# A change to a kernel

A Trainium2 kernel in raw Bass for eight cores. Each change is traced through the code before it is run; then its result is given, and at the end why.

## The inputs

From the reference program:

~~~python
kernel_name = 'mk_seq_postln_d1_jaxref_1024_c2f0b5'
def setup_inputs(seed: int = 0):
    np.random.seed(seed)
    _w = jnp.asarray
    def _L0_attn_setup():
        import jax, jax.numpy as jnp
        import numpy as np
        import math
        D = 1024
        key = jax.random.key(seed)
        ks = jax.random.split(key, 5)
        B, S = (4, 2048)
        scale = 1.0 / math.sqrt(D)
        x = jax.random.normal(ks[0], (B, S, D), dtype=jnp.float32)
        W_qkv = jax.random.normal(ks[1], (D, 3 * D), dtype=jnp.float32) * scale
        b_qkv = jax.random.normal(ks[2], (3 * D,), dtype=jnp.float32) * 0.01
        W_out = jax.random.normal(ks[3], (D, D), dtype=jnp.float32) * scale
        b_out = jax.random.normal(ks[4], (D,), dtype=jnp.float32) * 0.01
        return {'x': x, 'W_qkv': W_qkv, 'b_qkv': b_qkv, 'W_out': W_out, 'b_out': b_out}
    _L0_attn_in = _L0_attn_setup()
    def _L0_ffn_setup():
        import jax, jax.numpy as jnp
        import numpy as np
        DM, NE, ES, ESZ = (1024, 16, 4, 64)
        BATCH, SEQ = (8, 2048)
        key = jax.random.key(seed)
        k = jax.random.split(key, 5)
        scale = 0.02
        return {'x': jax.random.normal(k[0], (BATCH, SEQ, DM), dtype=jnp.float32), 'controller': jax.random.normal(k[1], (DM, NE, ES), dtype=jnp.float32) * scale, 'f1': jax.random.normal(k[2], (DM, NE, ES, ESZ), dtype=jnp.float32) * scale, 'f2': jax.random.normal(k[3], (NE, ES, ESZ, DM), dtype=jnp.float32) * scale, 'bias': jax.random.normal(k[4], (NE, ES, ESZ), dtype=jnp.float32) * scale}
    _L0_ffn_in = _L0_ffn_setup()
    _d = {
        "L0_attn_x": _L0_attn_in["x"],
        "L0_attn_W_qkv": _L0_attn_in["W_qkv"],
        "L0_attn_b_qkv": _L0_attn_in["b_qkv"],
        "L0_attn_W_out": _L0_attn_in["W_out"],
        "L0_attn_b_out": _L0_attn_in["b_out"],
        "L0_ffn_controller": _L0_ffn_in["controller"],
        "L0_ffn_f1": _L0_ffn_in["f1"],
        "L0_ffn_f2": _L0_ffn_in["f2"],
        "L0_ffn_bias": _L0_ffn_in["bias"],
    }
    _x0 = _d["L0_attn_x"]
    _d["L0_attn_x"] = jax.random.normal(jax.random.fold_in(jax.random.key(seed), 1), (8, 4096, 1024), dtype=_x0.dtype)
    del _x0
    return _d
~~~

## The kernel

This version passes the check below.

~~~python
import numpy as np
import ml_dtypes
from contextlib import ExitStack
import concourse.bass as bass
import concourse.mybir as mybir
from concourse.bass_utils import run_bass_kernel_spmd
F32 = mybir.dt.float32
BF16 = mybir.dt.bfloat16
AF = mybir.ActivationFunctionType
ALU = mybir.AluOpType
AX = mybir.AxisListType
S = 4096
D = 1024
NC = 8
ES = 64
FW = 64
G = S // 16
NT = S // 128
NH = 2 * NT
SCALE = 1.0 / 32.0
class Line:
    def __init__(self, sem):
        self.sem = sem
        self.n = 0
        self.ops = []
        self.passed = {}
    def wait(self, *tokens):
        for t in tokens:
            if t is not None and t[1] > self.passed.get(t[0], 0):
                self.passed[t[0]] = t[1]
                self.ops.append(("wait", t[0], t[1]))
    def do(self, fn):
        self.ops.append(("do", fn, None))
    def mark(self, fn):
        self.n += 1
        self.ops.append(("mark", fn, self.sem))
        return (self.sem, self.n)
def build_nc():
    nc = bass.Bass("TRN2", target_bir_lowering=False)
    def din(name, shape, dt=F32):
        return nc.dram_tensor(name, shape, dt, kind="ExternalInput").ap()
    x_d = din("x", [S, D])
    xt_d = din("xt", [D, S])
    wqt_d = din("wqt", [D, D])
    wkt_d = din("wkt", [D, D])
    wvt_d = din("wvt", [D, D])
    wo_d = din("wo", [D, D])
    bcol_d = din("bcol", [128, 24])
    bout_d = din("bout_t", [128, D])
    ctrl_d = din("ctrl", [128, NC * 128])
    f1_d = din("f1", [32 * 128, 1024])
    f2_d = din("f2", [ES * FW, D])
    fbias_d = din("fbias_t", [128, 32])
    tie_d = din("tie", [128, 136])
    glmask_d = din("glmask", [128, 8])
    ident_d = din("ident", [128, 128], BF16)
    y_d = nc.dram_tensor("y", [S, D], F32, kind="ExternalOutput").ap()
    hsp_d = nc.dram_tensor("hsp", [S, D], BF16, kind="Internal").ap()
    f1b_d = nc.dram_tensor("f1b", [32 * 128, 1024], BF16, kind="Internal").ap()
    f2b_d = nc.dram_tensor("f2b", [ES * FW, D], BF16, kind="Internal").ap()
    stack = ExitStack()
    def sb(name, shape, dt):
        return stack.enter_context(nc.sbuf_tensor(name, shape, dt))
    A = sb("arenaA", [128, 32768], BF16)
    B = sb("xT", [128, 32768], BF16)
    V = sb("vw", [128, 32768], BF16)
    WC = sb("wcrow", [128, 1024], F32)
    PC = sb("permC", [128, S], BF16)
    CB = sb("ctrlb", [128, NC * 128], BF16)
    IDT = sb("identb", [128, 128], BF16)
    FBT = sb("fbias", [128, 32], F32)
    GLM = sb("glm", [128, 8], F32)
    BC = sb("bcols", [128, 24], F32)
    BCB = sb("bcolsb", [128, 24], BF16)
    UB = sb("ubias", [128, 8], F32)
    SM = sb("small", [128, 64], F32)
    BN = sb("bnbuf", [128, 160], F32)
    PS = stack.enter_context(nc.psum_tensor("ps", [128, 4096], F32))
    def bank(i):
        return PS[:, i * 512:(i + 1) * 512]
    WV, WO, W2, AM = 0, 8192, 16384, 24576
    QP, P, PT, XR, HB, HT, RT = 0, 4096, 6144, 10240, 16384, 18432, 20480
    XRF = A[:, XR:XR + 6144].bitcast(F32)
    LGF = A[:, RT:RT + 544].bitcast(F32)
    LG = LGF[:, 0:128]
    TIE = LGF[:, 128:256]
    PEN = LGF[:, 256:264]
    GMX = LGF[:, 264:272]
    SCR = A[:, RT + 544:RT + 1568]
    PTM = A[:, 22528:24576]
    WQ, WK, STG = 0, 8192, 16384
    STF = V[:, STG:STG + 16384].bitcast(F32)
    CO = PC[:, 0:2048].bitcast(F32)
    BO = PC[:, 2048:4096].bitcast(F32)
    EPS = SM[:, 0:1]
    T, VE, C, GP, SP = Line("sT"), Line("sV"), Line("sC"), Line("sG"), Line("sS")
    chans = {}
    def dma(q, chan, dst, src, **kw):
        chans[chan] = chans.get(chan, 0) + 16
        q.ops.append(("dma", lambda e, d=dst, s=src, k=kw: e.dma_start(d, s, **k), chan))
        return (chan, chans[chan])
    def mm(out, lhsT, rhs, first, last, mark=False, **kw):
        fn = lambda e, o=out, l=lhsT, r=rhs, a=first, z=last, k=kw: e.matmul(o, l, r, start=a, stop=z, **k)
        if mark:
            return T.mark(fn)
        T.do(fn)
    def tpose(out, src, ident):
        return T.mark(lambda e, o=out, s=src, i=ident: e.transpose(o, s, i))
    def act(out, src, func, **kw):
        return C.mark(lambda e, o=out, s=src, f=func, k=kw: e.activation(o, s, f, **k))
    def ve(method, *a, **kw):
        return VE.mark(lambda e, m=method, a=a, k=kw: m(e, *a, **k))
    copy = lambda e, *a, **k: e.tensor_copy(*a, **k)
    tt = lambda e, *a, **k: e.tensor_tensor(*a, **k)
    ts = lambda e, *a, **k: e.tensor_scalar(*a, **k)
    stt = lambda e, *a, **k: e.scalar_tensor_tensor(*a, **k)
    rmax = lambda e, *a, **k: e.reduce_max(*a, **k)
    recip = lambda e, *a, **k: e.reciprocal(*a, **k)
    bns = lambda e, *a, **k: e.bn_stats(*a, **k)
    bna = lambda e, *a, **k: e.bn_aggr(*a, **k)
    mset = lambda e, *a, **k: e.memset(*a, **k)
    d_bc = dma(C, "bc", BC[:], bcol_d)
    t_eps = ve(mset, EPS, 1e-5)
    C.wait(t_eps)
    act(SM[:, 1:2], EPS, AF.Identity)
    VE.wait(d_bc)
    t_bcb = ve(copy, BCB[:], BC[:])
    def rows(src, d, col, width, dst):
        return (src[d * 128:(d + 1) * 128, col:col + width], dst)
    def halves(src, k, half, at, arena):
        return (src[k * 256:(k + 1) * 256, half * 512:half * 512 + 512].rearrange("(t p) c -> p t c", p=128),
                arena[:, at + k * 2048:at + (k + 1) * 2048].rearrange("p (t c) -> p t c", t=2)[:, :, half * 512:half * 512 + 512])
    feeds = []
    for right, left, r_at, l_at, arena in ((wkt_d, wqt_d, WK, WQ, V), (wo_d, wvt_d, WO, WV, A)):
        for k in range(4):
            for d in (2 * k, 2 * k + 1):
                feeds.append(rows(right, d, 0, 1024, arena[:, r_at + d * 1024:r_at + (d + 1) * 1024]))
            feeds.append(halves(left, k, 0, l_at, arena))
        for k in range(4):
            feeds.append(halves(left, k, 1, l_at, arena))
    for b in range(4):
        for c in range(NC):
            feeds.append(rows(xt_d, c, b * 1024, 1024, B[:, c * S + b * 1024:c * S + (b + 1) * 1024]))
    fed = [None] * len(feeds)
    def feed(j):
        src, dst = feeds[j]
        slot = STF[:, (j % 8) * 1024:(j % 8 + 1) * 1024]
        if len(dst.shape) == 3:
            slot = slot.rearrange("p (t c) -> p t c", t=2)
        if j >= 8:
            SP.wait(fed[j - 8])
        landed = dma(SP, "st%d" % (j % 8), slot, src)
        if j % 2 == 0:
            VE.wait(landed)
            fed[j] = ve(copy, dst, slot)
        else:
            C.wait(landed)
            fed[j] = act(dst, slot, AF.Identity)
    bank_free = [None] * 8
    def product(dst, left, right, first_feed, part):
        for d in range(NC):
            T.wait(fed[first_feed + d // 2 * 3 + d % 2], fed[first_feed + (12 + d // 2 if part else d // 2 * 3 + 2)])
            for r in range(4):
                for h in range(2):
                    bk = r * 2 + h
                    if d == 0:
                        T.wait(bank_free[bk])
                    row = part * 4 + r
                    done = mm(bank(bk), left(d)[:, row * 128:(row + 1) * 128],
                              right(d)[:, h * 512:(h + 1) * 512], d == 0, d == NC - 1, mark=True)
                    if d == NC - 1:
                        out = A[:, dst + row * 1024 + h * 512:dst + row * 1024 + (h + 1) * 512]
                        yield bk, done, out
    def evacuate(triples):
        toks = []
        for n, (bk, done, out) in enumerate(triples):
            if n % 2 == 0:
                VE.wait(done)
                bank_free[bk] = ve(copy, out, bank(bk))
            else:
                C.wait(done)
                bank_free[bk] = act(out, bank(bk), AF.Identity)
            toks.append(bank_free[bk])
        return toks
    wk = lambda d: V[:, WK + d * 1024:WK + (d + 1) * 1024]
    wq = lambda d: V[:, WQ + d * 1024:WQ + (d + 1) * 1024]
    wv = lambda d: A[:, WV + d * 1024:WV + (d + 1) * 1024]
    wo = lambda d: A[:, WO + d * 1024:WO + (d + 1) * 1024]
    def feed_to(n):
        while fed_n[0] < n:
            feed(fed_n[0])
            fed_n[0] += 1
    fed_n = [0]
    feed_to(13)
    am_done = evacuate(list(product(AM, wq, wk, 0, 0)))
    feed_to(22)
    GP.wait(fed[16])
    d_bo = dma(GP, "bo", BO, bout_d)
    d_cb = dma(GP, "cb", CB[:], ctrl_d)
    d_id = dma(GP, "id", IDT[:], ident_d)
    d_fb = dma(GP, "fb", FBT[:], fbias_d)
    d_gl = dma(GP, "gl", GLM[:], glmask_d)
    am_done += evacuate(list(product(AM, wq, wk, 0, 1)))
    feed_to(26)
    T.wait(t_bcb, bank_free[0], bank_free[1], bank_free[2])
    for m in range(NC):
        for d in range(NC):
            t_u = mm(bank(0)[:, m:m + 1], wk(d)[:, m * 128:(m + 1) * 128], BCB[:, d:d + 1],
                     d == 0, d == NC - 1, mark=(d == NC - 1))
    for h in range(2):
        for d in range(NC):
            t_wc = mm(bank(1 + h), BCB[:, 8 + d:9 + d].broadcast_to([128, 128]),
                      wq(d)[:, h * 512:(h + 1) * 512], d == 0, d == NC - 1, mark=(d == NC - 1))
    VE.wait(t_u)
    t_ub = ve(copy, UB[:], bank(0)[:, 0:8])
    VE.wait(t_wc)
    t_wcs = ve(copy, WC[:], PS[:, 512:3 * 512])
    bank_free[0], bank_free[1], bank_free[2] = t_ub, t_wcs, t_wcs
    feed_to(28)
    w2_done = evacuate(list(product(W2, wv, wo, 16, 0)))
    feed_to(34)
    w2_done += evacuate(list(product(W2, wv, wo, 16, 1)))
    feed_to(40)
    T.wait(bank_free[0], bank_free[1])
    for h in range(2):
        for d in range(NC):
            t_co = mm(bank(h), BCB[:, 16 + d:17 + d].broadcast_to([128, 128]),
                      wo(d)[:, h * 512:(h + 1) * 512], d == 0, d == NC - 1, mark=(d == NC - 1))
    VE.wait(t_co, d_bo)
    t_co2 = ve(tt, CO, PS[:, 0:1024], BO, ALU.add)
    bank_free[0], bank_free[1] = t_co2, t_co2
    T.wait(*w2_done)
    for t in range(NT):
        if t % 8 == 0:
            b = t // 8
            T.wait(*[fed[32 + b * 8 + c] for c in range(NC)])
        if t < 12:
            feed_to(40 + 2 * (t + 1))
        if t == 16:
            VE.wait(*fed)
        for h in range(2):
            bk = (t * 2 + h) % 8
            T.wait(bank_free[bk])
            for c in range(NC):
                done = mm(bank(bk), B[:, c * S + t * 128:c * S + (t + 1) * 128],
                          A[:, W2 + c * 1024 + h * 512:W2 + c * 1024 + (h + 1) * 512],
                          c == 0, c == NC - 1, mark=(c == NC - 1))
            VE.wait(done, t_wc)
            bank_free[bk] = ve(tt, V[:, t * 1024 + h * 512:t * 1024 + (h + 1) * 512],
                               bank(bk), CO[:, h * 512:(h + 1) * 512], ALU.add)
    v_done = t_co_used = bank_free[7]
    v_T = done
    cast_tok = [None, None]
    casts = [0]
    def cast_piece(n):
        if n < 32:
            cast_tok[0] = dma(GP, "fc1", f1b_d[n * 128:(n + 1) * 128, :], f1_d[n * 128:(n + 1) * 128, :])
        else:
            m = n - 32
            cast_tok[1] = dma(GP, "fc2", f2b_d[m * 128:(m + 1) * 128, :], f2_d[m * 128:(m + 1) * 128, :])
    XV = lambda i: XRF[:, (i % 3) * 1024:(i % 3 + 1) * 1024]
    HV = lambda i: A[:, HB + (i % 2) * 1024:HB + (i % 2 + 1) * 1024]
    HTV = lambda i: A[:, HT + (i % 2) * 1024:HT + (i % 2 + 1) * 1024]
    def sm(i, k, n=1):
        o = 4 + (i % 2) * 28 + k
        return SM[:, o:o + n]
    x_land = [None] * NT
    xr_free = [None] * NT
    c_tok = [None] * NT
    mx_tok = {}
    nb_tok = {}
    ex_tok = {}
    pt_tok = {}
    ct_tok = {}
    fac_tok = [None] * NT
    w_tok = [None] * NT
    m1_tok = [None] * NT
    m2_tok = [None] * NT
    agg_tok = [None] * NT
    rs_tok = [None] * NT
    h_tok = [None] * NT
    ht_tok = [None] * NT
    hst_tok = [None] * NT
    lgm_tok = [None] * NT
    lg_tok = [None] * NT
    prm_tok = [None] * NT
    ptr_tok = [None] * NT
    ptm_tok = [None] * NT
    d_tie = [None]
    def load_x(i):
        if i < NT:
            SP.wait(xr_free[i - 3] if i >= 3 else v_T)
            x_land[i] = dma(SP, "xr%d" % (i % 3), XV(i), x_d[i * 128:(i + 1) * 128, :])
    q_done = [None]
    def q_block(b):
        for m in range(NC):
            bk = m % 4
            T.wait(bank_free[bk])
            for c in range(NC):
                done = mm(bank(bk), A[:, AM + c * 1024 + m * 128:AM + c * 1024 + (m + 1) * 128],
                          B[:, c * S + b * 512:c * S + (b + 1) * 512], c == 0, c == NC - 1, mark=(c == NC - 1))
            q_done[0] = done
            C.wait(done)
            bank_free[bk] = act(A[:, QP + m * 512:QP + (m + 1) * 512], bank(bk), AF.Identity, bias=UB[:, m:m + 1])
        return bank_free[3]
    def scores(n):
        i, h = n // 2, n % 2
        for kb in range(4):
            T.wait(bank_free[kb])
            for c in range(NC):
                done = mm(bank(kb), A[:, QP + c * 512 + (i % 4) * 128:QP + c * 512 + (i % 4 + 1) * 128],
                          B[:, c * S + h * 2048 + kb * 512:c * S + h * 2048 + (kb + 1) * 512],
                          c == 0, c == NC - 1, mark=(c == NC - 1))
            mx_tok[n, kb] = done
    def maximum(n, kb):
        VE.wait(mx_tok[n, kb])
        mx_tok[n, kb] = ve(rmax, sm(n // 2, kb), bank(kb), AX.X)
    def row_const(i):
        VE.wait(x_land[i], t_wcs, c_tok[i - 1] if i >= 1 else None)
        c_tok[i] = ve(stt, SCR, XV(i), 1.0, WC[:], ALU.mult, ALU.mult, accum_out=sm(i, 5))
    def half_bias(n):
        i, h = n // 2, n % 2
        VE.wait(mx_tok[n, 3], ex_tok.get((n - 1, 1)))
        t = ve(rmax, sm(i, 4), sm(i, 0, 4), AX.X)
        VE.wait(t)
        t = ve(tt, sm(i, 6 + h), sm(i, 4), sm(i, 5), ALU.add)
        VE.wait(t)
        nb_tok[n] = ve(ts, sm(i, 8), sm(i, 6 + h), sm(i, 5), -SCALE, ALU.subtract, ALU.mult)
    def exponent(n):
        i, h = n // 2, n % 2
        C.wait(nb_tok[n])
        for p in range(2):
            C.wait(pt_tok.get((n - 1, p)))
            ex_tok[n, p] = act(A[:, P + p * 1024:P + (p + 1) * 1024], PS[:, p * 1024:(p + 1) * 1024], AF.Exp,
                               bias=sm(i, 8), scale=SCALE, accum_out=sm(i, 10 + 2 * h + p))
            bank_free[2 * p] = bank_free[2 * p + 1] = ex_tok[n, p]
    def turn(n):
        for p in range(2):
            SP.wait(ex_tok[n, p], ct_tok.get(n - 2))
            dst = A[:, PT + (n % 2) * 2048 + p * 1024:PT + (n % 2) * 2048 + (p + 1) * 1024].rearrange(
                "p (c r) -> p c r", c=8)
            pt_tok[n, p] = dma(SP, "pt%d" % ((n % 2) * 2 + p), dst, A[:, P + p * 1024:P + (p + 1) * 1024],
                               transpose=True)
    def context(n):
        i, h = n // 2, n % 2
        for kt in range(16):
            if kt % 8 == 0:
                T.wait(pt_tok[n, kt // 8])
            for v in range(2):
                bk = 4 + 2 * h + v
                if kt == 0:
                    T.wait(bank_free[bk])
                done = mm(bank(bk), A[:, PT + (n % 2) * 2048 + kt * 128:PT + (n % 2) * 2048 + (kt + 1) * 128],
                          V[:, (h * 16 + kt) * 1024 + v * 512:(h * 16 + kt) * 1024 + (v + 1) * 512],
                          kt == 0, kt == 15, mark=(kt == 15))
        ct_tok[n] = done
    def weights_of(i):
        VE.wait(nb_tok[2 * i], nb_tok[2 * i + 1])
        t = ve(tt, sm(i, 14), sm(i, 6), sm(i, 7), ALU.max)
        VE.wait(t)
        t = ve(ts, sm(i, 15), sm(i, 14), -SCALE, None, ALU.mult)
        C.wait(t)
        t = act(sm(i, 16, 2), sm(i, 6, 2), AF.Exp, bias=sm(i, 15), scale=SCALE)
        VE.wait(t, ex_tok[2 * i + 1, 1])
        t = ve(tt, sm(i, 18, 2), sm(i, 10, 4).rearrange("p (h t) -> p h t", t=2)[:, :, 0],
               sm(i, 10, 4).rearrange("p (h t) -> p h t", t=2)[:, :, 1], ALU.add)
        VE.wait(t)
        t = ve(tt, sm(i, 18, 2), sm(i, 18, 2), sm(i, 16, 2), ALU.mult)
        VE.wait(t)
        t = ve(tt, sm(i, 20), sm(i, 18), sm(i, 19), ALU.add)
        VE.wait(t)
        t = ve(recip, sm(i, 21), sm(i, 20))
        VE.wait(t)
        w_tok[i] = ve(ts, sm(i, 22, 2), sm(i, 16, 2), sm(i, 21), None, ALU.mult)
    def merge1(i):
        VE.wait(ct_tok[2 * i], w_tok[i], x_land[i])
        m1_tok[i] = ve(stt, XV(i), PS[:, 4 * 512:6 * 512], sm(i, 22), XV(i), ALU.mult, ALU.add)
        bank_free[4] = bank_free[5] = m1_tok[i]
    def merge2(i):
        VE.wait(ct_tok[2 * i + 1], m1_tok[i])
        m2_tok[i] = ve(stt, XV(i), PS[:, 6 * 512:8 * 512], sm(i, 23), XV(i), ALU.mult, ALU.add)
        bank_free[6] = bank_free[7] = m2_tok[i]
    def stats(i):
        VE.wait(m2_tok[i])
        o = (i % 2) * 16
        ve(bns, BN[:, o:o + 6], XV(i)[:, 0:512])
        t = ve(bns, BN[:, o + 6:o + 12], XV(i)[:, 512:1024])
        VE.wait(t)
        agg_tok[i] = ve(bna, BN[:, o + 12:o + 14], BN[:, o:o + 12])
    def rstd(i):
        o = (i % 2) * 16
        C.wait(agg_tok[i], t_eps)
        t = act(BN[:, o + 14:o + 15], BN[:, o + 13:o + 14], AF.Ln, bias=EPS)
        C.wait(t)
        rs_tok[i] = act(BN[:, o + 14:o + 15], BN[:, o + 14:o + 15], AF.Exp, scale=-0.5)
    def normal(i):
        o = (i % 2) * 16
        VE.wait(rs_tok[i], hst_tok[i - 2] if i >= 2 else None, ht_tok[i - 2] if i >= 2 else None)
        h_tok[i] = ve(ts, HV(i), XV(i), BN[:, o + 12:o + 13], BN[:, o + 14:o + 15], ALU.subtract, ALU.mult)
        xr_free[i] = h_tok[i]
    def store_h(i):
        GP.wait(h_tok[i])
        hst_tok[i] = dma(GP, "h%d" % (i % 2), hsp_d[i * 128:(i + 1) * 128, :], HV(i))
        SP.wait(h_tok[i], lgm_tok[i - 2] if i >= 2 else None)
        ht_tok[i] = dma(SP, "ht%d" % (i % 2), HTV(i).rearrange("p (c r) -> p c r", c=8), HV(i), transpose=True)
    def chosen_bank(i):
        return (3, 3) if i == NT - 1 else (6, 4)
    def logits(i):
        bk = chosen_bank(i)[0]
        T.wait(ht_tok[i], bank_free[bk], d_cb)
        for c in range(NC):
            done = mm(bank(bk)[:, 0:128], CB[:, c * 128:(c + 1) * 128], HTV(i)[:, c * 128:(c + 1) * 128],
                      c == 0, c == NC - 1, mark=(c == NC - 1))
        lgm_tok[i] = done
    def choose(i):
        bk = chosen_bank(i)[0]
        VE.wait(lgm_tok[i], d_tie[0])
        t = ve(tt, LG, bank(bk)[:, 0:128], TIE, ALU.add)
        bank_free[bk] = t
        VE.wait(t)
        l3 = LG.rearrange("p (g t) -> p g t", t=16)
        t = ve(rmax, GMX, l3, AX.X)
        VE.wait(t)
        t = ve(tt, GMX, GMX, PEN, ALU.add)
        VE.wait(t, t_co_used)
        prm_tok[i] = ve(tt, PC[:, i * 128:(i + 1) * 128].rearrange("p (g t) -> p g t", t=16), l3,
                        GMX.unsqueeze(2).broadcast_to([128, 8, 16]), ALU.is_equal)
    def turn_perm(i):
        bk = chosen_bank(i)[1]
        T.wait(prm_tok[i], bank_free[bk], d_id)
        ptr_tok[i] = tpose(bank(bk)[:, 0:64].bitcast(BF16), PC[:, i * 128:(i + 1) * 128], IDT[:])
    def keep_perm(i):
        VE.wait(ptr_tok[i])
        bk = chosen_bank(i)[1]
        v = bank(bk)[:, 0:64].bitcast(BF16).rearrange("p (q g e) -> p q e g", q=2, g=2)
        ptm_tok[i] = ve(rmax, PTM[:, i * 64:(i + 1) * 64].rearrange("p (q e) -> p q e", q=2), v, AX.X)
        bank_free[bk] = ptm_tok[i]
    SEL, INN, PB, F1S = 0, 8192, (24576, 16384), 28672
    INP, YS = (0, 16384), 24576
    YF = A[:, YS:YS + 8192].bitcast(F32)
    ST, MV, RS, SH = 32, 128, 144, 152
    hl_tok = {}
    pb_tok = {}
    g_tok = {}
    sel_tok = {}
    f1_ld = [None] * 32
    f1_tok = {}
    f2_ld = []
    in_tok = {}
    s_tok = {}
    inp_tok = {}
    sw_tok = [None] * 16
    co_tok = [None] * 64
    hr_ld = [None] * 64
    st_tok = [None] * 64
    ag_tok = [None] * NT
    ln2_tok = [None] * 8
    sh_tok = [None] * 8
    po_tok = [None] * 64
    y_dma = [None] * 64
    am_free = [None]
    def load_h(k, lo, hi, half):
        SP.wait(mx_tok[NH - 1, 3], pt_tok[NH - 1, 0], pt_tok[NH - 1, 1], *[hst_tok[t] for t in range(lo, hi)])
        cols = slice(half * 512, half * 512 + 512)
        tok = dma(SP, "hl%d" % (k + 10 * half),
                  B[:, lo * 1024:hi * 1024].rearrange("p (t d) -> p t d", d=1024)[:, :, cols],
                  hsp_d[lo * 128:hi * 128, :].rearrange("(t p) d -> p t d", p=128)[:, :, cols])
        for t in range(lo, hi):
            hl_tok[t, half] = tok
    h_parts = [(g, 4 * g, 4 * g + 4) for g in range(7)] + [(7, 28, 30), (8, 30, 31), (9, 31, 32)]
    def choices(ec, b):
        GP.wait(*[ptm_tok[t] for t in range(b * 8, b * 8 + 8)])
        GP.wait(d_gl, am_free[0])
        if ec == 1:
            GP.wait(hst_tok[NT - 1], hst_tok[NT - 2], ht_tok[NT - 1], ht_tok[NT - 2], lgm_tok[NT - 1])
        if ec >= 2:
            GP.wait(g_tok[(ec - 2) * 8 + 7, 2 * b + 1])
        o = PB[ec % 2] + b * 1024
        dst = A[:, o:o + 1024].rearrange("p (t g e i) -> p t g e i", t=8, g=2, e=16)
        src = PTM[:, b * 512:(b + 1) * 512].rearrange("p (t e) -> p t e", t=8)[:, :, ec * 16:(ec + 1) * 16]
        for g in range(2):
            pb_tok[ec, b] = GP.mark(lambda e, d=dst[:, :, g], s=src, g=g: e.tensor_tensor(
                d, s.unsqueeze(3).broadcast_to([128, 8, 16, 4]),
                GLM[:, g * 4:(g + 1) * 4].unsqueeze(1).unsqueeze(1).broadcast_to([128, 8, 16, 4]), ALU.mult))
    def gather(u, b, q):
        ec, c = u // 8, u % 8
        bk = b % 4 if u >= 3 or b >= 6 else b % 3
        T.wait(bank_free[bk], pb_tok[ec, b // 2])
        for k in range(4):
            t = b * 4 + k
            T.wait(hl_tok[t, c // 4])
            o = PB[ec % 2] + t * 128
            done = mm(bank(bk)[:, k * 128:(k + 1) * 128],
                      B[:, t * 1024 + c * 128:t * 1024 + (c + 1) * 128], A[:, o:o + 128],
                      k == 0, k == 3, mark=(k == 3))
        g_tok[u, b] = done
        src = bank(bk).rearrange("p (t x i) -> p x t i", t=4, i=4)
        o = SEL + (u % 2) * 4096
        dst = A[:, o:o + 4096].rearrange("p (x b t i) -> p x b t i", x=32, b=8, i=4)[:, :, b]
        q.wait(done, f1_tok.get((u - 2, b >= 6)))
        if q is C:
            tok = act(dst, src, AF.Identity)
        else:
            tok = ve(copy, dst, src)
        bank_free[bk] = tok
        sel_tok[u, b] = tok
    def load_f1(u):
        SP.wait(am_free[0], cast_tok[0], f1_tok.get((u - 4, True)))
        o = F1S + (u % 4) * 1024
        f1_ld[u] = dma(SP, "f1%d" % (u % 4), A[:, o:o + 1024], f1b_d[u * 128:(u + 1) * 128, :])
    def product1(u, parts=(0, 1)):
        ec, c = u // 8, u % 8
        lo, hi = (0 if 0 in parts else 96), (128 if 1 in parts else 96)
        T.wait(f1_ld[u], *[sel_tok[u, b] for b in range(lo // 16, hi // 16)])
        o = F1S + (u % 4) * 1024
        sel = A[:, SEL + (u % 2) * 4096:SEL + (u % 2 + 1) * 4096].rearrange("p (g e n) -> p g e n", g=2, e=16)
        for pl in range(8):
            if c == 0 and pl % 2 == 0:
                T.wait(bank_free[4 + pl // 2])
            out = PS[:, 2048 + pl * 256:2048 + (pl + 1) * 256].rearrange("p (g n) -> p g n", g=2)
            for r in range(2):
                pos = 4 * (pl // 2) + 2 * r + pl % 2
                done = mm(out[64 * r:64 * r + 64, :, lo:hi], A[:, o + (pl * 2 + r) * 64:o + (pl * 2 + r + 1) * 64],
                          sel[:, :, pos, lo:hi], c == 0 and pl % 2 == 0 and lo == 0, c == 7 and pl % 2 == 1,
                          mark=(pl == 7 and r == 1))
        for k in parts:
            f1_tok[u, k == 1] = done
    def rectify(ec):
        for pl in range(8):
            pr = ec * 8 + pl
            q = C if (pl // 2) % 2 == 0 else VE
            q.wait(f1_tok[ec * 8 + 7, True], d_fb)
            src = PS[:, 2048 + pl * 256:2048 + (pl + 1) * 256].rearrange("p (g b i) -> p g b i", g=2, b=4)
            dst = A[:, INN + pr * 256:INN + (pr + 1) * 256].rearrange("p (b g i) -> p g b i", g=2, b=4)
            if q is C:
                tok = act(dst, src, AF.Relu, bias=FBT[:, pr:pr + 1])
            else:
                tok = ve(ts, dst, src, FBT[:, pr:pr + 1], 0.0, ALU.add, ALU.max)
            in_tok[pr] = tok
            bank_free[4 + pl // 2] = tok
    def load_f2(k):
        SP.wait(ct_tok[NH - 1], cast_tok[1])
        f2_ld.append(dma(SP, "f2%d" % k, V[:, k * 4096:(k + 1) * 4096].rearrange("p (r d) -> p r d", d=1024),
                         f2b_d[k * 512:(k + 1) * 512, :].rearrange("(r p) d -> p r d", p=128)))
    def made_in(j, k):
        return (k % (4 if j < 3 else 2)) * 2
    def product2(j, k):
        if j > 15:
            return
        b, dq, b0 = j // 4, j % 4, made_in(j, k)
        T.wait(bank_free[b0], bank_free[b0 + 1])
        for m in range(2):
            for h in range(2):
                for r in range(2):
                    pr = h * 16 + 2 * k + m
                    T.wait(f2_ld[pr // 4], in_tok[pr])
                    lo, hi = 64 * r, 64 * r + 64
                    done = mm(PS[64 * h:64 * h + 64, (b0 + r) * 512 + m * 256:(b0 + r) * 512 + (m + 1) * 256],
                              A[lo:hi, INN + pr * 256 + b * 64:INN + pr * 256 + (b + 1) * 64],
                              V[lo:hi, pr * 1024 + dq * 256:pr * 1024 + (dq + 1) * 256],
                              m == 0, m == 1, mark=(m == 1 and h == 1 and r == 1))
        s_tok[j, k] = done
    def product2_out(j, k, q):
        b0 = made_in(j, k)
        src = PS[:, b0 * 512:b0 * 512 + 1024].rearrange("p (e d w) -> p d e w", e=4, w=2)
        o = INP[j % 2]
        dst = A[:, o:o + 8192].rearrange("p (d e w) -> p d e w", e=32, w=2)[:, :, 4 * k:4 * k + 4]
        q.wait(s_tok[j, k], sw_tok[j - 2] if j >= 2 else None, f1_tok[31, True], g_tok[31, 7])
        if q is C:
            tok = act(dst, src, AF.Identity)
        else:
            tok = ve(copy, dst, src)
        bank_free[b0] = bank_free[b0 + 1] = tok
        inp_tok[j, k] = tok
    def swap(j):
        VE.wait(*[inp_tok[j, k] for k in range(8)])
        VE.wait(g_tok[31, 7], co_tok[(j // 2 - 2) * 8 + 7] if j >= 4 else None)
        o, half = INP[j % 2], j // 2 % 2
        src = A[:, o:o + 8192].bitcast(F32).rearrange("p (d g w) -> p d g w", g=16, w=2)
        dst = B[:, half * 16384:(half + 1) * 16384].bitcast(F32).rearrange("p (g d w) -> p d g w", g=16, w=2)
        sw_tok[j] = ve(lambda e, *a: e.transpose(*a), dst[:, (j % 2) * 128:(j % 2 + 1) * 128], src)
    def place(m):
        s, i = m // 8, m % 8
        return s // 2, i, s % 2, s // 2 * 8 + i
    def summed_in(m):
        return m % 4 if 56 <= m < 60 else 4 + m % 4
    def hrv(m):
        if m >= 56:
            return A[:, INP[1] + (m - 56) * 512:INP[1] + (m - 55) * 512]
        return CB[:, (m % 2) * 512:(m % 2 + 1) * 512]
    def load_hr(m):
        b, i, half, t = place(m)
        SP.wait(lgm_tok[NT - 1], sw_tok[15] if m >= 56 else co_tok[m - 2] if m >= 2 else None)
        hr_ld[m] = dma(SP, "hr%d" % (m % 2 if m < 56 else m - 54), hrv(m), hsp_d[t * 128:(t + 1) * 128, half * 512:(half + 1) * 512])
    def combine(m):
        b, i, half, t = place(m)
        bk = summed_in(m)
        T.wait(bank_free[bk], hr_ld[m], sw_tok[m // 8 * 2], sw_tok[m // 8 * 2 + 1])
        mm(bank(bk), IDT[:], hrv(m), True, False)
        vals = B[:, half * 16384:(half + 1) * 16384].rearrange("p (g d k w) -> p g d k w", g=16, k=2, w=2)
        for k in range(4):
            done = mm(bank(bk)[32 * k:32 * k + 32, :], PC[:, t * 128 + k * 32:t * 128 + (k + 1) * 32],
                      vals[:, 2 * i + k // 2, :, k % 2], False, True, mark=(k == 3), tile_position=(0, 32 * k))
        co_tok[m] = done
        if m + 2 < 56:
            load_hr(m + 2)
    def stats2(m):
        b, i, half, t = place(m)
        o = ST + i * 12 + half * 6
        VE.wait(co_tok[m], ag_tok[t - 8] if t >= 8 else None)
        st_tok[m] = ve(bns, BN[:, o:o + 6], bank(summed_in(m)))
        if half:
            VE.wait(st_tok[m], st_tok[m - 8], po_tok[m - 16] if m >= 16 else None, first_tok[m - 16] if m >= 16 else None)
            ag_tok[t] = ve(bna, BN[:, MV + i * 2:MV + i * 2 + 2], BN[:, ST + i * 12:ST + i * 12 + 12])
    def rstd2(g):
        b, q = g // 2, g % 2
        C.wait(*[ag_tok[b * 8 + q * 4 + i] for i in range(4)])
        C.wait(*[po_tok[max((b - 1) * 16 + 8 + q * 4 + i, 0)] for i in range(4)])
        if b:
            C.wait(*[first_tok[(b - 1) * 16 + 8 + q * 4 + i] for i in range(4)])
        rs = BN[:, RS + q * 4:RS + q * 4 + 4]
        var = BN[:, MV:MV + 16].rearrange("p (i w) -> p i w", w=2)[:, q * 4:q * 4 + 4, 1]
        k = act(rs, var, AF.Ln, bias=EPS)
        C.wait(k)
        ln2_tok[g] = act(rs, rs, AF.Exp, scale=-0.5)
    def shift2(g):
        b, q = g // 2, g % 2
        mean = BN[:, MV:MV + 16].rearrange("p (i w) -> p i w", w=2)[:, q * 4:q * 4 + 4, 0]
        VE.wait(ln2_tok[g])
        sh_tok[g] = ve(stt, BN[:, SH + q * 4:SH + q * 4 + 4], mean, -1.0, BN[:, RS + q * 4:RS + q * 4 + 4],
                       ALU.mult, ALU.mult)
    first_tok = [None] * 64
    def finish2(m):
        b, i, half, t = place(m)
        first = YF[:, i * 512:(i + 1) * 512]
        bk = summed_in(m)
        if not half:
            C.wait(st_tok[m], y_dma[m - 16] if m >= 16 else f1_tok[31, True])
            po_tok[m] = act(first, bank(bk), AF.Identity)
        else:
            o = MV + i * 2
            if m >= 56:
                second = A[:, i * 1024:(i + 1) * 1024].bitcast(F32)
                C.wait(sh_tok[t // 4], sw_tok[14])
            else:
                second = WC[:, (m % 2) * 512:(m % 2 + 1) * 512]
                C.wait(sh_tok[t // 4], y_dma[last_second[m % 2]] if last_second[m % 2] else c_tok[NT - 1])
                last_second[m % 2] = m
            po_tok[m] = act(second, bank(bk), AF.Identity, scale=BN[:, RS + i:RS + i + 1], bias=BN[:, SH + i:SH + i + 1])
            SP.wait(po_tok[m])
            y_dma[m] = dma(SP, "yb%d" % (m % 2 if m < 56 else m - 54), y_d[t * 128:(t + 1) * 128, 512:1024], second)
            VE.wait(sh_tok[t // 4], po_tok[m - 8])
            first_tok[m] = ve(ts, first, first, BN[:, o:o + 1], BN[:, RS + i:RS + i + 1], ALU.subtract, ALU.mult)
            GP.wait(first_tok[m])
            y_dma[m - 8] = dma(GP, "ya%d" % i, y_d[t * 128:(t + 1) * 128, 0:512], first)
        bank_free[bk] = po_tok[m]
    last_second = [None, None]
    SP.wait(v_T)
    d_tie[0] = dma(SP, "tie", LGF[:, 128:264], tie_d)
    for i in range(3):
        load_x(i)
    T.wait(t_ub, v_done)
    q_block(0)
    row_const(0)
    T.wait(bank_free[3])
    scores(0)
    for kb in range(4):
        maximum(0, kb)
    half_bias(0)
    exponent(0)
    turn(0)
    for n in range(NH + 2):
        e = n + 1
        if e < NH:
            if e % 8 == 0:
                T.wait(q_block(e // 8))
                am_free[0] = q_done[0]
            scores(e)
        first = n >= 1 and n % 2 == 1 and (n - 1) // 2 < NT
        second = n >= 2 and n % 2 == 0 and (n - 2) // 2 < NT
        if first:
            merge1((n - 1) // 2)
        if second:
            merge2((n - 2) // 2)
        if e < NH:
            maximum(e, 0)
        if second:
            stats((n - 2) // 2)
            rstd((n - 2) // 2)
        if e < NH:
            maximum(e, 1)
        if n >= 3 and n % 2 == 1:
            choose((n - 3) // 2)
        if n >= 4 and n % 2 == 0:
            keep_perm((n - 4) // 2)
        if second:
            normal((n - 2) // 2)
            store_h((n - 2) // 2)
            load_x((n - 2) // 2 + 3)
        if e < NH:
            maximum(e, 2)
            maximum(e, 3)
            if e % 2 == 0:
                row_const(e // 2)
            half_bias(e)
            exponent(e)
            if e % 2 == 1:
                weights_of(e // 2)
            turn(e)
        if n < NH:
            GP.wait(ct_tok.get(n - 1))
            while casts[0] < min(64, (n + 1) * 64 // 52):
                cast_piece(casts[0])
                casts[0] += 1
            context(n)
        if n == 58:
            for u in range(4):
                load_f1(u)
            for b in range(3):
                choices(0, b)
        if e == NH - 1:
            for part in h_parts[:9]:
                load_h(*part, 0)
        if n == NH:
            load_h(*h_parts[9], 0)
            for part in h_parts:
                load_h(*part, 1)
            for b in range(6):
                gather(0, b, C)
            product1(0, (0,))
            for b in range(6):
                gather(1, b, C if b % 2 == 0 else VE)
        if n >= 2 and n % 2 == 0 and (n - 2) // 2 < NT:
            logits((n - 2) // 2)
        if n == NH:
            product1(1, (0,))
        if n == NH + 1:
            for b in range(6):
                gather(2, b, C)
        if n >= 3 and n % 2 == 1:
            turn_perm((n - 3) // 2)
    keep_perm(NT - 1)
    product1(2, (0,))
    choices(0, 3)
    for u in range(3):
        gather(u, 6, C)
        gather(u, 7, VE)
        if u > 0:
            product1(u - 1, (1,))
    for u in range(3, 33):
        if u < 32 and u % 8 == 3 and u // 8 < 3:
            for b in range(4):
                choices(u // 8 + 1, b)
        if u < 32:
            for b in range(4):
                gather(u, b, C if b % 2 == 0 else VE)
        product1(u - 1, (1,) if u == 3 else (0, 1))
        if u < 32:
            for b in range(4, 8):
                gather(u, b, C if b % 2 == 0 or (u % 2 == 0 and b == 7) else VE)
        if u + 3 < 32 or u == 3:
            for w in range(4 if u == 3 else u + 3, u + 4):
                load_f1(w)
        if u % 3 == 0 and u // 3 <= 8:
            load_f2(u // 3 - 1)
        if u % 8 == 0:
            rectify(u // 8 - 1)
    load_hr(0)
    load_hr(1)
    product2(0, 0)
    for j in range(17):
        make, new, old = j < 16, j >= 3, j >= 4
        norm = old and (j - 4) % 4 >= 2
        g = (j - 4) // 4 * 2 + (j - 4) % 2
        if norm:
            rstd2(g)
        for k in range(8):
            if make:
                product2(*((j, k + 1) if k < 7 else (j + 1, 0)))
                product2_out(j, k, VE if j < 3 and k % 2 == 0 else C)
            if k == 0 and norm:
                shift2(g)
            if k == 2 and j > 0:
                swap(j - 1)
                if j == 16:
                    for m in range(56, 64):
                        load_hr(m)
            if new and 2 <= k <= 5:
                combine((j - 3) * 4 + k - 2)
            if old and 1 <= k <= 4:
                finish2((j - 4) * 4 + k - 1)
        if new:
            for i in range(4):
                stats2((j - 3) * 4 + i)
    for m in range(56, 60):
        combine(m)
    for m in range(52, 56):
        finish2(m)
    for m in range(60, 64):
        combine(m)
    for m in range(56, 60):
        stats2(m)
    rstd2(6)
    stats2(60)
    stats2(61)
    shift2(6)
    for m in (56, 57):
        finish2(m)
    stats2(62)
    stats2(63)
    rstd2(7)
    for m in (58, 59):
        finish2(m)
    shift2(7)
    for m in range(60, 64):
        finish2(m)
    for c, v in chans.items():
        GP.wait((c, v))
    for q in (T, VE, C):
        GP.wait((q.sem, q.n))
    names = [q.sem for q in (T, VE, C, GP, SP)] + list(chans)
    sems = {s: stack.enter_context(nc.semaphore(s)) for s in names}
    def run(q, e):
        for kind, a, b in q.ops:
            if kind == "wait":
                e.wait_ge(sems[a], b)
            elif kind == "do":
                a(e)
            elif kind == "mark":
                a(e).then_inc(sems[b], 1)
            else:
                a(e).then_inc(sems[b], 16)
    block = stack.enter_context(nc.Block())
    with stack:
        block.tensor(lambda e: run(T, e))
        block.vector(lambda e: run(VE, e))
        block.scalar(lambda e: run(C, e))
        block.gpsimd(lambda e: run(GP, e))
        block.sync(lambda e: run(SP, e))
    return nc
def _lay_out(W_qkv, b_qkv, W_out, b_out, controller, f1, f2, fbias):
    f32 = lambda a: np.asarray(a, np.float32)
    cc = np.ascontiguousarray
    w = f32(W_qkv)
    b = f32(b_qkv)
    half, place = np.meshgrid(np.arange(2), np.arange(32), indexing="ij")
    es_at = ((half * 16 + 2 * (place // 4) + place % 2) * 2 + (place // 2) % 2)
    rows = np.repeat(es_at[:, None, :], 2, axis=1).reshape(128)
    ctrl = f32(controller).reshape(NC, 128, ES)[:, :, rows].transpose(1, 0, 2).reshape(128, NC * 128)
    tie = np.tile(np.linspace(0.0, 1e-6, 16, dtype=np.float32), (128, 8))
    parity = np.arange(128)[:, None] // 32 % 2
    pen = np.where(np.arange(8)[None, :] % 2 == parity, 0.0, 1e30).astype(np.float32)
    tie = np.concatenate([tie, pen], axis=1)
    group = np.array([(j % 4) * 2 + j // 4 for j in range(8)])
    return {
        "wqt": cc(w[:, 0:D].T), "wkt": cc(w[:, D:2 * D].T), "wvt": cc(w[:, 2 * D:3 * D].T),
        "wo": cc(f32(W_out)),
        "bcol": cc(b.reshape(24, 128).T),
        "bout_t": cc(np.tile(f32(b_out), (128, 1))),
        "ctrl": cc(ctrl),
        "f1": cc(f32(f1).reshape(NC, 128, 4, 1024).transpose(2, 0, 1, 3).reshape(32 * 128, 1024)),
        "f2": cc(f32(f2).reshape(ES * FW, D)),
        "fbias_t": cc(f32(fbias).reshape(32, 128).T),
        "tie": cc(tie),
        "glmask": cc((np.arange(128)[:, None] // 16 == group[None, :]).astype(np.float32)),
        "ident": cc(np.eye(128, dtype=ml_dtypes.bfloat16)),
    }
def kernel(L0_attn_x, L0_attn_W_qkv, L0_attn_b_qkv, L0_attn_W_out, L0_attn_b_out,
           L0_ffn_controller, L0_ffn_f1, L0_ffn_f2, L0_ffn_bias):
    x = np.asarray(L0_attn_x, dtype=np.float32)
    shared = _lay_out(L0_attn_W_qkv, L0_attn_b_qkv, L0_attn_W_out, L0_attn_b_out,
                      L0_ffn_controller, L0_ffn_f1, L0_ffn_f2, L0_ffn_bias)
    nc = build_nc()
    in_maps = []
    for b in range(x.shape[0]):
        m = dict(shared)
        m["x"] = np.ascontiguousarray(x[b])
        m["xt"] = np.ascontiguousarray(x[b].T)
        in_maps.append(m)
    res = run_bass_kernel_spmd(nc, in_maps, core_ids=list(range(x.shape[0])))
    return np.stack([np.asarray(r["y"], np.float32) for r in res.results], axis=0)
~~~

## The check

Each version is built for the chip and then run in the instruction-level simulator with its race detector on. The run must end, and the outputs must be finite and agree with the reference within bounds. A version can fail by a data race, a semaphore race, a deadlock, NaN or inf, wrong values, a read of memory that it has not written, or a refusal by the build. The simulator fills memory that was never written with NaN and refuses most reads of bytes that still belong to an earlier tile.

## Change 1, to the kernel above

~~~diff
--- before.py
+++ after.py
@@ -586,11 +586,11 @@
         return m % 4 if 56 <= m < 60 else 4 + m % 4
     def hrv(m):
         if m >= 56:
-            return A[:, INP[1] + (m - 56) * 512:INP[1] + (m - 55) * 512]
+            return A[:, INP[0] + (m - 56) * 512:INP[0] + (m - 55) * 512]
         return CB[:, (m % 2) * 512:(m % 2 + 1) * 512]
     def load_hr(m):
         b, i, half, t = place(m)
-        SP.wait(lgm_tok[NT - 1], sw_tok[15] if m >= 56 else co_tok[m - 2] if m >= 2 else None)
+        SP.wait(lgm_tok[NT - 1], sw_tok[14] if m >= 56 else co_tok[m - 2] if m >= 2 else None)
         hr_ld[m] = dma(SP, "hr%d" % (m % 2 if m < 56 else m - 54), hrv(m), hsp_d[t * 128:(t + 1) * 128, half * 512:(half + 1) * 512])
     def combine(m):
         b, i, half, t = place(m)
@@ -604,11 +604,31 @@
         co_tok[m] = done
         if m + 2 < 56:
             load_hr(m + 2)
+    def combine_last(m, part):
+        b, i, half, t = place(m)
+        bk = summed_in(m)
+        if part == 0:
+            T.wait(bank_free[bk], hr_ld[m], sw_tok[14])
+            mm(bank(bk), IDT[:], hrv(m), True, False)
+        else:
+            T.wait(sw_tok[15])
+        vals = B[:, 16384:32768].rearrange("p (g d k w) -> p g d k w", g=16, k=2, w=2)
+        for k in range(4):
+            done = mm(bank(bk)[32 * k:32 * k + 32, part * 256:(part + 1) * 256],
+                      PC[:, t * 128 + k * 32:t * 128 + (k + 1) * 32],
+                      vals[:, 2 * i + k // 2, part * 128:(part + 1) * 128, k % 2], False, part == 1,
+                      mark=(k == 3), tile_position=(0, 32 * k))
+        co_tok[m] = done
     def stats2(m):
         b, i, half, t = place(m)
         o = ST + i * 12 + half * 6
         VE.wait(co_tok[m], ag_tok[t - 8] if t >= 8 else None)
-        st_tok[m] = ve(bns, BN[:, o:o + 6], bank(summed_in(m)))
+        if 52 <= m < 56:
+            VE.wait(po_tok[m])
+            src = YF[:, i * 512:(i + 1) * 512]
+        else:
+            src = bank(summed_in(m))
+        st_tok[m] = ve(bns, BN[:, o:o + 6], src)
         if half:
             VE.wait(st_tok[m], st_tok[m - 8], po_tok[m - 16] if m >= 16 else None, first_tok[m - 16] if m >= 16 else None)
             ag_tok[t] = ve(bna, BN[:, MV + i * 2:MV + i * 2 + 2], BN[:, ST + i * 12:ST + i * 12 + 12])
@@ -623,6 +643,43 @@
         k = act(rs, var, AF.Ln, bias=EPS)
         C.wait(k)
         ln2_tok[g] = act(rs, rs, AF.Exp, scale=-0.5)
+    def pair_last(i):
+        C.wait(ag_tok[24 + i], ag_tok[25 + i], po_tok[40 + i], po_tok[41 + i], first_tok[40 + i], first_tok[41 + i])
+        rs = BN[:, RS + i:RS + i + 2]
+        mv = BN[:, MV:MV + 16].rearrange("p (i w) -> p i w", w=2)
+        k = act(rs, mv[:, i:i + 2, 1], AF.Ln, bias=EPS)
+        C.wait(k)
+        rs_last[i] = act(rs, rs, AF.Exp, scale=-0.5)
+        VE.wait(rs_last[i])
+        sh_last[i] = ve(stt, BN[:, SH + i:SH + i + 2], mv[:, i:i + 2, 0], -1.0, rs, ALU.mult, ALU.mult)
+    rs_last = {}
+    sh_last = {}
+    def keep_last(m):
+        b, i, half, t = place(m)
+        C.wait(co_tok[m], y_dma[m - 16])
+        po_tok[m] = act(YF[:, i * 512:(i + 1) * 512], bank(summed_in(m)), AF.Identity)
+        bank_free[summed_in(m)] = po_tok[m]
+    def second_last(m):
+        b, i, half, t = place(m)
+        o = INP[0] + 4096 + i * 1024 if i < 4 else INP[1] + (i - 4) * 1024
+        out = A[:, o:o + 1024].bitcast(F32)
+        C.wait(sh_last[i // 2 * 2], sw_tok[14] if i < 4 else sw_tok[15])
+        po_tok[m] = act(out, bank(summed_in(m)), AF.Identity, scale=BN[:, RS + i:RS + i + 1],
+                        bias=BN[:, SH + i:SH + i + 1])
+        SP.wait(po_tok[m])
+        y_dma[m] = dma(SP, "yb%d" % (m - 54), y_d[t * 128:(t + 1) * 128, 512:1024], out)
+    def first_last(m, q):
+        b, i, half, t = place(m)
+        first = YF[:, i * 512:(i + 1) * 512]
+        if q is C:
+            C.wait(sh_last[i // 2 * 2], po_tok[m - 8])
+            tok = act(first, first, AF.Identity, scale=BN[:, RS + i:RS + i + 1], bias=BN[:, SH + i:SH + i + 1])
+        else:
+            VE.wait(rs_last[i // 2 * 2], po_tok[m - 8], st_tok[m - 8])
+            tok = ve(ts, first, first, BN[:, MV + i * 2:MV + i * 2 + 1], BN[:, RS + i:RS + i + 1],
+                     ALU.subtract, ALU.mult)
+        GP.wait(tok)
+        y_dma[m - 8] = dma(GP, "ya%d" % i, y_d[t * 128:(t + 1) * 128, 0:512], first)
     def shift2(g):
         b, q = g // 2, g % 2
         mean = BN[:, MV:MV + 16].rearrange("p (i w) -> p i w", w=2)[:, q * 4:q * 4 + 4, 0]
@@ -639,16 +696,12 @@
             po_tok[m] = act(first, bank(bk), AF.Identity)
         else:
             o = MV + i * 2
-            if m >= 56:
-                second = A[:, i * 1024:(i + 1) * 1024].bitcast(F32)
-                C.wait(sh_tok[t // 4], sw_tok[14])
-            else:
-                second = WC[:, (m % 2) * 512:(m % 2 + 1) * 512]
-                C.wait(sh_tok[t // 4], y_dma[last_second[m % 2]] if last_second[m % 2] else c_tok[NT - 1])
-                last_second[m % 2] = m
+            second = WC[:, (m % 2) * 512:(m % 2 + 1) * 512]
+            C.wait(sh_tok[t // 4], y_dma[last_second[m % 2]] if last_second[m % 2] else c_tok[NT - 1])
+            last_second[m % 2] = m
             po_tok[m] = act(second, bank(bk), AF.Identity, scale=BN[:, RS + i:RS + i + 1], bias=BN[:, SH + i:SH + i + 1])
             SP.wait(po_tok[m])
-            y_dma[m] = dma(SP, "yb%d" % (m % 2 if m < 56 else m - 54), y_d[t * 128:(t + 1) * 128, 512:1024], second)
+            y_dma[m] = dma(SP, "yb%d" % (m % 2), y_d[t * 128:(t + 1) * 128, 512:1024], second)
             VE.wait(sh_tok[t // 4], po_tok[m - 8])
             first_tok[m] = ve(ts, first, first, BN[:, o:o + 1], BN[:, RS + i:RS + i + 1], ALU.subtract, ALU.mult)
             GP.wait(first_tok[m])
@@ -782,38 +835,45 @@
                 shift2(g)
             if k == 2 and j > 0:
                 swap(j - 1)
-                if j == 16:
-                    for m in range(56, 64):
-                        load_hr(m)
             if new and 2 <= k <= 5:
                 combine((j - 3) * 4 + k - 2)
             if old and 1 <= k <= 4:
                 finish2((j - 4) * 4 + k - 1)
-        if new:
+        if new and make:
             for i in range(4):
                 stats2((j - 3) * 4 + i)
+        if j == 15:
+            for m in range(56, 64):
+                load_hr(m)
     for m in range(56, 60):
-        combine(m)
+        combine_last(m, 0)
+    for m in range(56, 60):
+        combine_last(m, 1)
     for m in range(52, 56):
-        finish2(m)
+        keep_last(m)
+    for i in (0, 2):
+        stats2(56 + i)
+        stats2(57 + i)
+    for m in range(52, 56):
+        stats2(m)
+    for i in (0, 2):
+        pair_last(i)
+        second_last(56 + i)
+        second_last(57 + i)
     for m in range(60, 64):
-        combine(m)
+        combine_last(m, 0)
+        combine_last(m, 1)
     for m in range(56, 60):
-        stats2(m)
-    rstd2(6)
-    stats2(60)
-    stats2(61)
-    shift2(6)
-    for m in (56, 57):
-        finish2(m)
-    stats2(62)
-    stats2(63)
-    rstd2(7)
-    for m in (58, 59):
-        finish2(m)
-    shift2(7)
-    for m in range(60, 64):
-        finish2(m)
+        first_last(m, C)
+    for i in (4, 6):
+        stats2(56 + i)
+        stats2(57 + i)
+    for i in (4, 6):
+        pair_last(i)
+        second_last(56 + i)
+        second_last(57 + i)
+        first_last(56 + i, VE)
+        first_last(57 + i, VE)
     for c, v in chans.items():
         GP.wait((c, v))
     for q in (T, VE, C):
~~~

### Trace

1. The hunks.
- `hrv`: rows for m ≥ 56 move from A[16384:20480] to A[0:4096] (`INP[0]`).
- `load_hr`: the wait for m ≥ 56 becomes `sw_tok[14]`.
- `combine_last`: new; banks `summed_in(m)`, column halves 0:256 and 256:512, `sw_tok[14]`, `sw_tok[15]`.
- `stats2`: m 52..55 read `YF` after `po_tok[m]`.
- `pair_last`, `keep_last`, `second_last`, `first_last`: new; BN columns RS, SH, MV, `YF`, A staging, channels yb2..yb9, ya0..ya7.
- `finish2`: the m ≥ 56 branch goes.
- Main loop: `load_hr(56..63)` moves to the end of j = 15; `stats2` is skipped at j = 16.
- Tail: new order.

2. `hrv` and `load_hr`. Is A[0:4096] free? `INP[0]` is last written by `product2_out(14, k)` and last read by `swap(14)`, issued at j = 15, k = 2, so `sw_tok[14]` exists at the end of j = 15. `swap(14)` waits on all `inp_tok[14, k]`. j = 16 has `make` false, so no further writer. Channels are hr2..hr9, one DMA each. Could SP block in a cycle? `swap(14)` needs `co_tok[47]`, whose `load_hr(47)` sits earlier on SP. Both questions close on `SP.wait(... sw_tok[14])`.

3. Data mapping of `combine_last`. m = 56..63 gives s = 7, b = 3, half = 1, so B[16384:32768] is right. `swap(14)` has half `7 % 2 = 1` and writes d 0:128; `swap(15)` writes d 128:256. In bf16 the region is (g 16, d 256, k 2, w 2). The moving operand [128 d, 2 w] gives 256 columns; column = d·2 + w, so part 0 maps to 0:256 and part 1 to 256:512. Each part waits on the swap that writes it. With strided reads of d 0:128 interleaved by g, part 0 touches no byte of `swap(15)`: per g, part 0 spans 512 elements of 1024.

4. Accumulation. The identity matmul has start True over the whole bank and all 128 partitions, which sets the bits on all 512 columns; all later matmuls add. m = 56..59 use banks 0..3, one group per bank, so no start clears another group's bits. The stop flag: in part 0 the quadrant matmuls have stop False, in part 1 stop True once per quadrant. The Trainium skill, PSUM — Partial Sum Buffer, states that the last flag has no effect on the data. Each quadrant is closed once, before any read, since `co_tok[m]` is overwritten by part 1 before `stats2(56..59)` is traced.

5. Banks 0..3 before `combine_last(56, 0)`. `made_in(15, k)` alternates 0 and 2; `bank_free[0..3]` are the ScalarE tokens of `product2_out(15, 6)` and `(15, 7)`. `T.wait(bank_free[bk])` covers them.

6. Banks 4..7 for m = 52..55. `combine(52..55)` at j = 16 waits on `po_tok[48..51]`, set by `finish2` at k = 1..4, each one step before the `combine` at k = 2..5. `finish2(48..51)` needs `st_tok[48..51]`, made at j = 15. `keep_last(m)` waits `co_tok[m]` and `y_dma[m - 16]`: `y_dma[36..39]` come from `finish2(44..47)` at j = 15 and read `YF` slots 4..7, the slots being overwritten. `stats2(52..55)` now reads `YF`, so only ScalarE reads these banks; `bank_free[4..7] = po_tok[52..55]` guards `combine_last(60..63, 0)`. For m = 52..55 no bank is read by two engines.

7. `stats2(56..59)`. Waits: `co_tok[m]`, `ag_tok[16..19]`, then `st_tok[48..51]`, `po_tok[40..43]`, `first_tok[40..43]`, all set. The MV columns for i = 0..3 were also read by `rstd2(4)` on ScalarE, which precedes `po_tok[40]` through `sh_tok[4]`. For i = 4..7, `po_tok[44]` follows `sh_tok[5]` likewise. `stats2(52..55)` waits `ag_tok[20..23]` before overwriting ST, and `stats2(60..63)` waits `st_tok[52..55]`, traced earlier. ST and MV are ordered.

8. `pair_last(i)`. i = 0: RS 144:146 written after `po_tok[40], [41]` and `first_tok[40], [41]`, the last readers of batch 2. The earlier RS reader `shift2(4)` precedes `po_tok[40]`. SH 152:154 is written on VectorE after `rs_last[0]`, which follows those ScalarE reads. i = 6 uses `ag_tok[30], [31]`, `po_tok[46], [47]`; all are set before tracing. The strided `mv[:, i:i + 2, 1]` has shape [128, 2], matching `rs`. Operands are SBUF fp32 from partition 0.

9. `second_last`. i = 0..3: offsets 4096, 5120, 6144, 7168, ending at 8192, inside `INP[0]` and clear of `hrv` at 0:4096; `sw_tok[14]` is awaited. i = 4..7: 16384..20480 inside `INP[1]`, after `sw_tok[15]`; `YS` begins at 24576. Does ScalarE read the bank while VectorE does? `sh_last` follows `ag_tok[24 + i]`, which follows `st_tok[m]` for both tiles of the pair, and each m has its own bank. That chain also gives `co_tok[m]`. Channels yb2..yb9 are each used once, and `finish2` now reaches only yb0 and yb1 (m ≤ 47 for halves).

10. `first_last(56..59, C)`. In place on `YF` slots 0..3, written by `po_tok[48..51]`, which is awaited. Is there a VectorE reader? `stats2(48..51)` reads the banks, not `YF`, so none. The value is x·rs + sh with sh = −mean·rs, the same normalisation. `first_last(60..63, VE)` waits `rs_last`, `po_tok[52..55]` and `st_tok[52..55]`, the last covering the `bn_stats` read on the same engine; its MV scalar was written by `ag_tok`, behind `rs_last`.

11. Channels ya. ya0 carries `y_dma[0], [16], [32]`, now `[48]`. The next DMA on the channel must follow the previous completion: `finish2(48)` waits `y_dma[32]` before `po_tok[48]`, which precedes the token GpSimd awaits. For ya4..ya7, `keep_last` waits `y_dma[36..39]`. Increments stay ordered with their waits.

12. Output cover. Tiles 24..31 get columns 512:1024 from `second_last(56..63)` and 0:512 from `first_last(56..63)`. The removed `rstd2(6)`, `rstd2(7)`, `shift2(6)`, `shift2(7)` have no remaining reader: `norm` at j = 14, 15 gives g = 4, 5, and j = 16 has `norm` false.

13. Queue cycles in the tail. ScalarE: keep 52..55, pair 0, seconds, pair 2, seconds, firsts, pair 4, seconds, pair 6, seconds. VectorE: `swap(15)`, stats 56..59, stats 52..55, shifts 0 and 2, stats 60..63, shift 4, firsts, shift 6, firsts. TensorE: `combine(52..55)`, 56..59, 60..63. Of the `combine` tokens, `swap(15)` needs `co_tok[47]` only. Each wait points at a token traced earlier, so program order itself is a valid schedule. The final GpSimd waits cover all channels.

14. Weighing. No fault was found. The riskiest new access is the ScalarE read of `bank(summed_in(m))` in `second_last` with no direct wait on TensorE; it is closed by `C.wait(sh_last[i // 2 * 2], ...)` through `ag_tok` and `st_tok`. The second is the reuse of `INP[0]`, closed by `sw_tok[14]`. The version is expected to pass.

Verdict before the run: it passes the check (chance of passing: 88 in 100).

### Result

The version passed the check.

## Why change 1 passed

A near version failed with a data race:

~~~text
PsumBankConflict: PSUM bank conflict (core 0): DVE READ(ps) and the earlier Activation READ(ps) both use PSUM bank 4, partitions 0-31, and nothing orders them: the earlier instruction is Activation instruction #683 and engine DVE is only synchronized with Activation instructions through #682.
Prior Instruction I-14407 : ACT Activation out=[dt.float32@arenaA_set+14336:[[16384, 128], [1, 512]]] in=[dt.float32@ps_set+2048:[[4096, 128], [1, 512]], 0, 1, 0] func=ActivationFunctionType.Identity  update:S[sC]++1
Current Instruction I-12909 : DVE BNStats out=[dt.float32@bnbuf_set+80:[[160, 128], [1, 6]]] in=[dt.float32@ps_set+2048:[[4096, 128], [1, 512]]]  update:S[sV]++1
~~~

From that version to this one:

~~~diff
--- before.py
+++ after.py
@@ -609,5 +609,5 @@
         bk = summed_in(m)
         if part == 0:
-            T.wait(bank_free[bk], st_tok[m - 8] if m >= 60 else None, hr_ld[m], sw_tok[14])
+            T.wait(bank_free[bk], hr_ld[m], sw_tok[14])
             mm(bank(bk), IDT[:], hrv(m), True, False)
         else:
@@ -624,5 +624,10 @@
         o = ST + i * 12 + half * 6
         VE.wait(co_tok[m], ag_tok[t - 8] if t >= 8 else None)
-        st_tok[m] = ve(bns, BN[:, o:o + 6], bank(summed_in(m)))
+        if 52 <= m < 56:
+            VE.wait(po_tok[m])
+            src = YF[:, i * 512:(i + 1) * 512]
+        else:
+            src = bank(summed_in(m))
+        st_tok[m] = ve(bns, BN[:, o:o + 6], src)
         if half:
             VE.wait(st_tok[m], st_tok[m - 8], po_tok[m - 16] if m >= 16 else None, first_tok[m - 16] if m >= 16 else None)
@@ -671,5 +676,5 @@
             tok = act(first, first, AF.Identity, scale=BN[:, RS + i:RS + i + 1], bias=BN[:, SH + i:SH + i + 1])
         else:
-            VE.wait(rs_last[i // 2 * 2], po_tok[m - 8])
+            VE.wait(rs_last[i // 2 * 2], po_tok[m - 8], st_tok[m - 8])
             tok = ve(ts, first, first, BN[:, MV + i * 2:MV + i * 2 + 1], BN[:, RS + i:RS + i + 1],
                      ALU.subtract, ALU.mult)
~~~

The place most open to a fault is PSUM banks 4..7 for m = 52..55. The new `keep_last` waits only on `co_tok[m]` and `y_dma[m - 16]` before ScalarE copies the bank to `YF`. In the kernel before the change, `finish2` made this copy behind `C.wait(st_tok[m], ...)`, which put it after the VectorE `bn_stats` read.

In the near version `stats2` still read `bank(summed_in(m))`, so nothing ordered the two reads. The message matches m = 52:
- `ps_set+2048` is bank 4.
- `arenaA_set+14336` is 24576/2 + 4·512, which is `YF` slot 4, written by `keep_last(52)`.
- `bnbuf_set+80` is `ST` + 4·12, written by `stats2(52)`.

The rule comes from the Trainium skill, PSUM — Partial Sum Buffer, and the message agrees with it. Two engines must not access one bank and quadrant at once, two reads included; on the chip this raises an error and colliding readers mostly get wrong data.

The branch `if 52 <= m < 56: VE.wait(po_tok[m]); src = YF[...]` removes the conflict. VectorE now reads the SBUF copy after ScalarE has written it, so ScalarE is the only reader of those four sums, and `bank_free[4..7] = po_tok[52..55]` is enough before `combine_last(60..63, 0)` reuses the banks. Neither version's behaviour on a chip was run.

The trace in hindsight. The forecast was right. Step 6 decided it: "`stats2(52..55)` now reads `YF`, so only ScalarE reads these banks" names the change that separates this version from the failing one. Step 14 ranked the bank read in `second_last` as the riskiest access, while the near run puts the real risk at `keep_last` against `stats2(52..55)`. The pass settles, for the build and the simulator only, that the split accumulation with its stop flags in step 4 is accepted and sums correctly.

To carry over. When a change lets ScalarE evacuate a PSUM bank without the wait that used to put it after a VectorE read, list every reader of that bank. Check that a semaphore orders the two reads or that one has moved to an SBUF copy, because two reads of one bank and quadrant also collide.
